# Moving the per-step output-weight multiply of the attention heads from the Vector engine to GpSimd, beside the row scatter

A Trainium2 kernel in raw Bass, reviewed for correctness before it was run.

## The reference

~~~python
import numpy as np
import jax
import jax.numpy as jnp
def _softmax(x, axis=-1):
    return jax.nn.softmax(x, axis=axis)
def _gelu(x):
    return jax.nn.gelu(x, approximate=True)
def _silu(x):
    return jax.nn.silu(x)
def _sigmoid(x):
    return jax.nn.sigmoid(x)
def _layernorm(x, axis=-1, eps=1e-05):
    m = jnp.mean(x, axis=axis, keepdims=True)
    v = jnp.var(x, axis=axis, keepdims=True)
    return (x - m) / jnp.sqrt(v + eps)
def _scatter_add(tgt, idx, src, axis=0):
    return tgt.at[idx].add(src)
def _segment_sum(src, seg, n):
    return jax.ops.segment_sum(src, seg, n)
kernel_name = 'mk_xattn_ffn_d1_seqx_r4_112bde'
def setup_inputs(seed: int=0):
    np.random.seed(seed)
    _w = jnp.asarray
    def _rec_inputs():
        import jax
        import jax.numpy as jnp
        _rk = jax.random.key(seed)
        x = -0.0005207 + 1.001 * jax.random.normal(jax.random.fold_in(_rk, 1), (32, 128, 256), jnp.float32)
        _lenS = 128 - jax.random.randint(jax.random.fold_in(_rk, 7), (32,), 0, max(1, 128 // 4) + 1, jnp.int32)
        _lenS2 = 128 - jax.random.randint(jax.random.fold_in(_rk, 8), (32,), 0, max(1, 128 // 4) + 1, jnp.int32)
        _ctx_1024P = jax.random.normal(jax.random.fold_in(_rk, 11), (32, 16, 256), jnp.float32)
        _ctx_1024c = jax.random.dirichlet(jax.random.fold_in(_rk, 511), 0.3 * jnp.ones((16,), jnp.float32), (32, 128))
        _ctx_1024t = jnp.einsum('bsk,bkd->bsd', _ctx_1024c, _ctx_1024P)
        _ctx_1024t = _ctx_1024t * jax.lax.rsqrt(jnp.mean(jnp.square(_ctx_1024t)) + 1e-12) * 0.953939
        ctx_1024 = -0.000514642 + 1.00011 * (_ctx_1024t + 0.3 * jax.random.normal(jax.random.fold_in(_rk, 611), (32, 128, 256), jnp.float32))
        return (x, ctx_1024)
    x, ctx_1024 = _rec_inputs()
    def _L0_xattn_setup():
        import jax, jax.numpy as jnp
        import numpy as np
        B, S, E, NH = (1, 512, 256, 8)
        DH = E // NH
        EPS = 1e-06
        LN_EPS = 1e-05
        key = jax.random.key(seed)
        ks = jax.random.split(key, 8)
        q = jax.random.normal(ks[0], (B, S, E), dtype=jnp.float32)
        k = jax.random.normal(ks[1], (B, S, E), dtype=jnp.float32)
        v = jax.random.normal(ks[2], (B, S, E), dtype=jnp.float32)
        scale = 1.0 / np.sqrt(3 * E)
        igate_w = jax.random.normal(ks[3], (NH, 3 * E), dtype=jnp.float32) * scale
        igate_b = jax.random.normal(ks[4], (NH,), dtype=jnp.float32) * 0.1
        fgate_w = jax.random.normal(ks[5], (NH, 3 * E), dtype=jnp.float32) * scale
        fgate_b = jnp.linspace(3.0, 6.0, NH, dtype=jnp.float32)
        out_w = 1.0 + 0.1 * jax.random.normal(ks[6], (E,), dtype=jnp.float32)
        return {'q': q, 'k': k, 'v': v, 'igate_w': igate_w, 'igate_b': igate_b, 'fgate_w': fgate_w, 'fgate_b': fgate_b, 'out_w': out_w}
    _L0_xattn_all = _L0_xattn_setup()
    _L0_xattn_in = {k: v for k, v in _L0_xattn_all.items() if k in ('igate_w', 'igate_b', 'fgate_w', 'fgate_b', 'out_w')}
    del _L0_xattn_all
    def _L0_ffn_setup():
        import jax, jax.numpy as jnp
        import numpy as np
        TOP_K = 2
        key = jax.random.key(seed)
        ks = jax.random.split(key, 6)
        B, S, D, F, E = (2, 512, 256, 1024, 8)
        sd = 1.0 / np.sqrt(D)
        sf = 1.0 / np.sqrt(F)
        return {'x': jax.random.normal(ks[0], (B, S, D), jnp.float32), 'gate_w': jax.random.normal(ks[1], (D, E), jnp.float32) * sd, 'w1': jax.random.normal(ks[2], (E, D, F), jnp.float32) * sd, 'b1': jax.random.normal(ks[3], (E, F), jnp.float32) * 0.01, 'w2': jax.random.normal(ks[4], (E, F, D), jnp.float32) * sf, 'b2': jax.random.normal(ks[5], (E, D), jnp.float32) * 0.01}
    _L0_ffn_all = _L0_ffn_setup()
    _L0_ffn_in = {k: v for k, v in _L0_ffn_all.items() if k in ('gate_w', 'w1', 'b1', 'w2', 'b2')}
    del _L0_ffn_all
    return {'x': x, 'ctx_1024': ctx_1024, 'L0_xattn_igate_w': _L0_xattn_in['igate_w'], 'L0_xattn_igate_b': _L0_xattn_in['igate_b'], 'L0_xattn_fgate_w': _L0_xattn_in['fgate_w'], 'L0_xattn_fgate_b': _L0_xattn_in['fgate_b'], 'L0_xattn_out_w': _L0_xattn_in['out_w'], 'L0_ffn_gate_w': _L0_ffn_in['gate_w'], 'L0_ffn_w1': _L0_ffn_in['w1'], 'L0_ffn_b1': _L0_ffn_in['b1'], 'L0_ffn_w2': _L0_ffn_in['w2'], 'L0_ffn_b2': _L0_ffn_in['b2']}
def reference(x, ctx_1024, L0_xattn_igate_w, L0_xattn_igate_b, L0_xattn_fgate_w, L0_xattn_fgate_b, L0_xattn_out_w, L0_ffn_gate_w, L0_ffn_w1, L0_ffn_b1, L0_ffn_w2, L0_ffn_b2):
    import jax
    import jax.numpy as jnp
    def _L0_xattn_ref(q, k, v, igate_w, igate_b, fgate_w, fgate_b, out_w):
        import jax, jax.numpy as jnp
        import numpy as np
        B, S, E, NH = (1, 512, 256, 8)
        DH = E // NH
        EPS = 1e-06
        LN_EPS = 1e-05
        Bq, Sq, Eq = q.shape
        nh = igate_b.shape[0]
        dh = Eq // nh
        gi = jnp.concatenate([q, k, v], axis=-1)
        ig = (gi @ igate_w.T + igate_b).transpose(0, 2, 1)
        fg = (gi @ fgate_w.T + fgate_b).transpose(0, 2, 1)
        qh = q.reshape(Bq, Sq, nh, dh).transpose(0, 2, 1, 3)
        kh = k.reshape(Bq, Sq, nh, dh).transpose(0, 2, 1, 3)
        vh = v.reshape(Bq, Sq, nh, dh).transpose(0, 2, 1, 3)
        log_f = jax.nn.log_sigmoid(fg)
        cs = jnp.cumsum(log_f, axis=-1)
        diff = cs[..., :, None] - cs[..., None, :]
        mask = jnp.tril(jnp.ones((Sq, Sq), dtype=bool))
        log_fg_mat = jnp.where(mask, diff, -jnp.inf)
        log_D = log_fg_mat + ig[..., None, :]
        max_log_D = jnp.max(log_D, axis=-1, keepdims=True)
        D = jnp.exp(log_D - max_log_D)
        qk = jnp.einsum('bhsd,bhtd->bhst', qh, kh) / jnp.sqrt(jnp.float32(dh))
        C = qk * D
        normalizer = jnp.maximum(jnp.abs(C.sum(-1, keepdims=True)), jnp.exp(-max_log_D))
        h = jnp.einsum('bhst,bhtd->bhsd', C / (normalizer + EPS), vh)
        mean = h.mean(-1, keepdims=True)
        var = ((h - mean) ** 2).mean(-1, keepdims=True)
        hn = (h - mean) / jnp.sqrt(var + LN_EPS)
        hn = hn * out_w.reshape(nh, dh)[None, :, None, :]
        return hn.transpose(0, 2, 1, 3).reshape(Bq, Sq, Eq)
    def _L0_ffn_ref(x, gate_w, w1, b1, w2, b2):
        import jax, jax.numpy as jnp
        import numpy as np
        TOP_K = 2
        B, S, D = x.shape
        T = B * S
        xf = x.reshape(T, D)
        gate_scores = jax.nn.softmax(xf @ gate_w, axis=-1)
        topk_scores, topk_idx = jax.lax.top_k(gate_scores, TOP_K)
        topk_scores = topk_scores / jnp.sum(topk_scores, axis=-1, keepdims=True)
        h = jax.nn.gelu(jnp.einsum('td,edf->etf', xf, w1) + b1[:, None, :], approximate=False)
        y = jnp.einsum('etf,efd->etd', h, w2) + b2[:, None, :]
        tok = jnp.arange(T)
        y_sel = y[topk_idx.T, tok[None, :]]
        out = jnp.einsum('kt,ktd->td', topk_scores.T, y_sel)
        return out.reshape(B, S, D)
    x = x + _L0_xattn_ref(_layernorm(x, axis=-1), ctx_1024, ctx_1024, L0_xattn_igate_w, L0_xattn_igate_b, L0_xattn_fgate_w, L0_xattn_fgate_b, L0_xattn_out_w)
    x = x + _L0_ffn_ref(_layernorm(x, axis=-1), L0_ffn_gate_w, L0_ffn_w1, L0_ffn_b1, L0_ffn_w2, L0_ffn_b2)
    return x
_drawn_inputs = setup_inputs
def setup_inputs(seed=0):
    import zlib
    import numpy as np
    out = dict(_drawn_inputs(seed))
    spreads = {}
    factors = {'L0_xattn_igate_b': 64.0, 'L0_ffn_b1': 8.0, 'L0_ffn_b2': 8.0}
    for name, (base, spread) in spreads.items():
        noise = np.random.default_rng([zlib.crc32(name.encode()), seed]).standard_normal(out[name].shape)
        drawn = base * np.exp(spread * noise) if base else spread * noise
        out[name] = jnp.asarray(drawn.astype(out[name].dtype))
    for name, factor in factors.items():
        out[name] = (out[name] * factor).astype(out[name].dtype)
    return out
~~~

## The kernel before

This version passed the check below.

Parts that the change does not touch are left out, as marked.

~~~python
from contextlib import ExitStack
import concourse.bass as bass
from concourse import mybir
ALU = mybir.AluOpType
ACT = mybir.ActivationFunctionType
AX = mybir.AxisListType.X
F32 = mybir.dt.float32
F16 = mybir.dt.float16
BF16 = mybir.dt.bfloat16
I32 = mybir.dt.int32
P = 128
R = 2 * P
EPS = 1e-6
LN_EPS = 1e-5
BIG = 1e30
HUGE = 1e20
W_SCALE = 64.0
class Chain:
    def __init__(self, sem, per_step):
        self.sem, self.per_step, self.base, self.n = sem, per_step, 0, 0
    def begin(self, step, n=0):
        self.base, self.n = step * self.per_step, n
# ... lines 23 to 32 left out
def build(nc, x, ctx_in, igate_w, igate_b, fgate_w, fgate_b, out_w, gate_w, w1, b1, w2, b2, out):
    NB, S, D = x.shape
    NH = igate_b.shape[0]
    DH = D // NH
    HG = P // DH
    KC = D // P
    NE, _, F = w1.shape
    FC = F // P
    SB = 4
    NSTEP = NB // SB
    T = NB * S
    G = SB * NH
    QK_SCALE = float(DH) ** -0.5
    assert S == P and D == KC * P and NH == KC * HG and NSTEP % 2 == 0
    NT = (2 * T + NE * (R - 1)) // R
    NBIG = 2 * T // R
    NV = 2 * NE
    REGION = T + R
    PAD_ROW = NE * REGION
    TABLE = PAD_ROW + R
    ROW = D + P // 8
    F_TOK, F_REV, F_LESS, F_SECOND = D, D + 1, D + 2, D + 3
    LOOP_TURNS = (NBIG - 3) // 4
    EARLY = 13
    EARLY_STEPS = 5
    LATE = NT - EARLY
    LATE_BIG = NBIG - EARLY
    assert NT == NBIG + NE - 1 and R == 2 * P and NE % 2 == 0
    LOOP_FIRST = EARLY // 4
    assert EARLY_STEPS * SB * S * 2 // R - (NE - 1) >= EARLY and EARLY == 4 * LOOP_FIRST + 1
    HALVES = ((0, 0), (0, 1), (1, 0))
    DVE_NEXT, DVE_GATES, DVE_HERE, DVE_LAST, ACT_NEXT, ACT_HERE, ACT_LAST = 11, 2, 8, 8, 1, 1, 1
    DVE_CHOOSE, DVE_RECORDS = 9, 7
    DVE_SPLIT = 3
# ... lines 67 to 70 left out
    table = nc.dram_tensor("expert_rows", (TABLE, ROW), F32, kind="Internal").ap()
    w1_dram = w1.rearrange("e (k p) f -> (e k) p f", p=P)
    w2_dram = w2.rearrange("e (h c p) d -> (e h) p c d", h=2, p=P)
    NPIECE = NE * 4
    PW = 1024
    assert NPIECE == NB and F == PW and FC * D == 2 * PW
    with ExitStack() as ctx:
        def sb(name, shape, dt=F32):
            return ctx.enter_context(nc.sbuf_tensor(name, shape, dt))
        def sem(name):
            return ctx.enter_context(nc.semaphore(name))
# ... lines 82 to 90 left out
        E = sb("decay_slots", [P, SB, NH, P])
        Hs = sb("h_slots", [P, SB, NH, DH + 1])
        work = sb("work", [P, SB, D])
        stage = sb("weight_stage", [P, 2, PW])
        ident = sb("ident", [P, P])
# ... lines 96 to 106 left out
        parts = sb("three_parts", [3 * G, 2, 2, P], BF16)
        outw = sb("out_w_rows", [P, D])
        gbias = sb("gate_bias_rows", [P, 2, NH])
        wraw = E[0:2 * NH, 0, :, :].rearrange("p a c -> p (a c)")[:, 0:3 * D]
# ... lines 111 to 190 left out
        ps_s = ctx.enter_context(nc.psum_tensor("scores", [P, HG, 512], F32))
        ps_h = ctx.enter_context(nc.psum_tensor("pv", [P, 512], F32))
        ps_m = ctx.enter_context(nc.psum_tensor("gate_bank", [P, 512], F32))
        ps_x = ctx.enter_context(nc.psum_tensor("route_bank", [P, 512], F32))
        ps_t = ctx.enter_context(nc.psum_tensor("turn_bank", [P, 512], F32))
# ... lines 196 to 201 left out
        ps_tot = ps_x[:, 128:128 + NE]
        s_held = sem("held")
        s_const = sem("const_in")
        s_b2 = sem("b2_in")
# ... lines 206 to 241 left out
        s_xb = sem("xf_scale_ready")
        s_ho = sem("h_scaled")
        s_hw = sem("h_weighted")
        s_qn = sem("q_normed")
        s_vc = sem("v_ready")
# ... lines 247 to 288 left out
        SCATTERED = SB * 16
# ... lines 290 to 298 left out
        NEXT_LAST, LAST = divmod(NSTEP - 2, 2), divmod(NSTEP - 1, 2)
        SLOTS_FULL = [(EARLY_STEPS + 1 - n) // 2 for n in range(2)]
        SLOT = (R // P) * ROW
# ... lines 302 to 309 left out
        yo = [v_last[:, b * 2 * D:(b + 1) * 2 * D].rearrange("p (b d) -> p b d", d=D) for b in range(2)]
        yo += [work[:, 2 * b:2 * b + 2, :] for b in range(2)]
        low_homes = [xfn[:, :, :, :].rearrange("p a j w -> p (a j w)")[:, s * 1024:(s + 1) * 1024].bitcast(F16)
                     for s in range(2)]
# ... lines 314 to 316 left out
        NLOW = len(w1_low)
        ps_xt = ps_t
        ps_y = (ps_h, ps_m)
        FQ = FC // 4
# ... lines 321 to 353 left out
        with nc.Block() as block:
            @block.sync
            def _(sp):
                def consts():
                    sp.dma_start(gwr, gate_w.rearrange("(k p) e -> p k e", p=P)).then_inc(s_const, 16)
                    sp.dma_start(outw[:, :], out_w.partition_broadcast(P)).then_inc(s_const, 16)
                    for a, gate in ((0, igate_b), (1, fgate_b)):
                        sp.dma_start(graw[:, a, :], gate.partition_broadcast(P)).then_inc(s_const, 16)
                def weights(step, n):
                    g, half, q = number(step), n % 2, n // 2
                    if n >= 2 or some(step, 1):
                        sp.wait_ge(s_lo, g * 4 + (n - 1))
                        sp.sem_inc(s_held, 1)
                    dst = stage[:, half, :]
                    if half:
                        dst = dst.rearrange("p (c d) -> p c d", d=D)
                    sp.dma_start(dst, (w1_dram, w2_dram)[half][g * 2 + q]).then_inc(s_w[half], 16)
                def load_x(step):
                    g = number(step)
                    if some(step, 1):
                        sp.wait_ge(s_tq, g * SB)
                        sp.sem_inc(s_held, 1)
                    sp.dma_start(xin[:, :, :], xs_dram[g]).then_inc(s_x, 16)
                def load_ctx(step):
                    g = number(step)
                    if some(step, 1):
                        sp.wait_ge(s_tq, g * SB)
                        sp.sem_inc(s_held, 1)
                        sp.wait_ge(s_vm, g * 2)
                        sp.sem_inc(s_held, 1)
                    sp.dma_start(ctxb[:, :, :], ctx_dram[g]).then_inc(s_ctx, 16)
                def load_residual(step):
                    g = number(step)
                    if some(step, 1):
                        sp.wait_ge(s_xf, g * SB)
                        sp.sem_inc(s_held, 1)
                        sp.wait_ge(s_xo, g * 16)
                        sp.sem_inc(s_held, 1)
                    sp.dma_start(xres[:, :, :], xs_dram[g]).then_inc(s_xr, 16)
                def write_x1(step):
                    g = number(step)
                    sp.wait_ge(s_x1, g + 1)
                    sp.sem_inc(s_held, 1)
                    sp.dma_start(out_dram[g], xres[:, :, :]).then_inc(s_xo, 16)
                def body(last, step, nxt, after):
# ... lines 399 to 413 left out
                def clear(row):
                    sp.dma_start(table[row, :].rearrange("(b p) w -> p b w", p=P),
                                 zeros.unsqueeze(1).broadcast_to([P, R // P, ROW])).then_inc(s_clear, 16)
                def first_steps():
                    load_x(S0)
# ... lines 419 to 505 left out
            def _(pool):
                pool.sem_inc(s_af, FREE0)
                pool.memset(ident[:, :], 0.0).then_inc(s_c0, 1)
                pool.memset(tri[:, :], 1.0).then_inc(s_c0, 1)
# ... lines 510 to 513 left out
                pool.wait_ge(s_c0, 9)
                pool.affine_select(out=ident[:, :], in_=ident[:, :], compare_op=ALU.not_equal, fill=1.0,
                                   base=0, pattern=[[-1, P]], channel_multiplier=1).then_inc(s_cp, 1)
                pool.affine_select(out=tri[:, :], in_=tri[:, :], compare_op=ALU.is_ge, fill=0.0,
                                   base=0, pattern=[[1, P]], channel_multiplier=-1).then_inc(s_cp, 1)
                pool.affine_select(out=tri_s[:, :], in_=tri_s[:, :], compare_op=ALU.is_ge, fill=0.0,
                                   base=-1, pattern=[[1, P]], channel_multiplier=-1).then_inc(s_cp, 1)
                pool.memset(ones[:, :], 1.0).then_inc(s_cp, 1)
                pool.memset(low[:, :], -3e38).then_inc(s_cp, 1)
                pool.affine_select(out=never[:, :], in_=never[:, :], compare_op=ALU.is_ge, fill=-BIG,
                                   base=0, pattern=[[1, P]], channel_multiplier=-1).then_inc(s_cp, 1)
                for to, one in ((ident_h, 1.0), (minus_h, -1.0)):
                    pool.affine_select(out=to[:, :], in_=to[:, :], compare_op=ALU.not_equal, fill=one,
                                       base=0, pattern=[[-1, P]], channel_multiplier=1).then_inc(s_cp, 1)
                for n, (to, one) in enumerate(((pick, 1.0), (unpick, -1.0))):
                    for r in range(3):
                        if r:
                            pool.wait_ge(s_pick[n], r)
                        pool.affine_select(out=to[:, :], in_=to[:, :], compare_op=ALU.not_equal, fill=one,
                                           base=-G * r, pattern=[[-1, G]],
                                           channel_multiplier=1).then_inc(s_pick[n], 1)
                heads = meanw[:, :].rearrange("p (k e) -> p k e", k=HG)
                pool.affine_select(out=heads, in_=heads, compare_op=ALU.is_ge, fill=0.0, base=0,
                                   pattern=[[-DH, HG], [0, DH]], channel_multiplier=1).then_inc(s_mean, 1)
                pool.wait_ge(s_mean, 1)
                pool.affine_select(out=heads, in_=heads, compare_op=ALU.is_ge, fill=0.0, base=DH - 1,
                                   pattern=[[DH, HG], [0, DH]], channel_multiplier=-1).then_inc(s_cp, 1)
                for p in range(2):
                    pool.memset(vaug[:, p, :, :, DH:DH + 1], 1.0).then_inc(s_cp, 1)
                pool.iota(it_rev[:, :, :], [[0, SB], [-1, NE]], base=NE, channel_multiplier=0).then_inc(s_cp, 1)
                pool.iota(it_base[:, :], [[REGION, NE]], base=0, channel_multiplier=0).then_inc(s_cp, 1)
                pool.iota(tile_i[:, :], [[1, LATE]], base=0, channel_multiplier=0).then_inc(s_cp, 1)
                pool.memset(split_i[:, 0:LATE_BIG - 1], 0.0).then_inc(s_cp, 1)
                pool.iota(split_i[:, LATE_BIG - 1:LATE], [[1, NE // 2], [0, 2]], base=0,
                          channel_multiplier=0).then_inc(s_cp, 1)
                pool.memset(second_i[:, 0:LATE_BIG + 1], 0.0).then_inc(s_cp, 1)
                pool.iota(second_i[:, LATE_BIG + 1:LATE], [[0, NE // 2 - 1], [-P, 2]], base=P,
                          channel_multiplier=0).then_inc(s_cp, 1)
                pool.iota(past_i[:, :], [[P, R // P]], base=1, channel_multiplier=1).then_inc(s_cp, 1)
                for p in range(2):
                    pool.memset(xfn[:, p, :, D:ROW], 0.0).then_inc(s_cp, 1)
                def scatter(step):
                    g = number(step)
                    if some(step, 2):
                        for done in s_sc[step[1]]:
                            pool.wait_ge(done, step[0] * SCATTERED)
                            pool.sem_inc(s_held, 1)
                    else:
                        pool.wait_ge(s_cp, 21)
                    pool.iota(xfn[:, step[1], :, F_TOK].bitcast(I32), [[S, SB]], base=g * SB * S,
                              channel_multiplier=1).then_inc(s_tok, 1)
                    pool.wait_ge(s_tok, g + 1)
                    pool.wait_ge(s_rec, g + 1)
                    pool.sem_inc(s_held, 1)
                    for j in range(SB):
                        for k in range(2):
                            if j:
                                pool.wait_ge(s_sc[step[1]][k], step[0] * SCATTERED + j * 16)
                                pool.sem_inc(s_held, 1)
                            pool.indirect_dma_start(
                                table, bass.IndirectOffsetOnAxis(ap=sloti[:, step[1], j, k:k + 1], axis=0),
                                xfn[:, step[1], j, :], None, bounds_check=TABLE - 1,
                                oob_is_err=False).then_inc(s_sc[step[1]][k], 16)
                def body(last, step, nxt, after):
                    if last is not None:
                        scatter(last)
                def first_steps():
                    scatter(S0)
                first_steps()
                run_steps(body, pool)
                def add_rows(tr):
                    k = tr.slot(-1)
                    for b in range(tr.rows(-1) // P):
                        pool.wait_ge(s_y, tr.t * 2 + (Y0 - 1 + b))
                        pool.sem_inc(s_held, 1)
                        pool.indirect_dma_start(out_rows, bass.IndirectOffsetOnAxis(ap=ids[:, k, b:b + 1], axis=0),
                                                yo[k][:, b, :], None, bounds_check=T - 1, oob_is_err=False,
                                                compute_op=ALU.add).then_inc(s_add, 16)
                    halves = max(tr.t - NBIG, 0) if isinstance(tr.t, int) else 0
                    pool.wait_ge(s_add, tr.t * (16 * 2) - 16 * halves)
                    pool.sem_inc(s_af, 1)
                def turn(tr, first, left):
                    add_rows(tr)
                pool.wait_ge(s_pv, (NSTEP - 1) * SB)
                pool.memset(zeros, 0.0).then_inc(s_zero, 1)
                pool.wait_ge(s_xo, 16 * EARLY_STEPS)
                for n in range(1, 3):
                    add_rows(Turn(0, n))
                scatter(NEXT_LAST)
                for n in range(3, 7):
                    add_rows(Turn(0, n))
                scatter(LAST)
                for n in range(7, EARLY):
                    add_rows(Turn(0, n))
                pool.wait_ge(s_xo, 16 * NSTEP)
                late_turns(pool, turn)
            @block.scalar
            def _(act):
                act.preload_act_table_set("natural_log_exp_and_others")
                for o, gate in ((0, igate_w), (NH, fgate_w)):
                    for r in range(HG):
                        act.dma_start(wraw[o + KC * r:o + KC * r + KC, :], gate[r::HG, :]).then_inc(s_const, 16)
                act.dma_start(b1raw, b1.rearrange("e (c p) -> (e c) p", p=P)).then_inc(s_const, 16)
                def rsqrt_guess(var, ln, y, chain, ready, done, count):
                    act.wait_ge(ready, count)
                    chain.link(act, act.activation(ln, var, ACT.Ln))
                    act.activation(y, ln, ACT.Exp, scale=-0.5).then_inc(done, 1)
                def next_guess(step):
                    c_an.begin(number(step))
# ... lines 623 to 687 left out
                def h_out(step, j):
# ... lines 689 to 693 left out
                    act.activation(Hs[:, j, :, :], h, ACT.Copy)
                    act.activation(work[:, j, :].rearrange("p (h e) -> p h e", h=NH), h[:, :, 0:DH],
                                   ACT.Square).then_inc(s_hev, 1)
                def h_guess(step):
# ... lines 698 to 997 left out
            def _(pe):
# ... lines 999 to 1025 left out
                def decay_args(step, j, r):
# ... lines 1027 to 1032 left out
                    pe.matmul(ps_t[:, :], parts[:, step[1], 0, :],
                              pick[:, first:first + HG].unsqueeze(2).broadcast_to([3 * G, HG, P]),
                              start=True, stop=False)
                    for u in range(HG):
                        pe.matmul(ps_t[:, u * P:(u + 1) * P],
                                  unpick[:, first + u:first + u + 1].broadcast_to([3 * G, P]),
                                  parts[:, step[1], 1, :], start=False, stop=False)
                    pe.matmul(ps_t[:, :], ident_h[:, :], never[:, :].unsqueeze(1).broadcast_to([P, HG, P]),
                              start=False, stop=True).then_inc(s_ar, 1)
                def gates(step):
# ... lines 1043 to 1064 left out
                def turn_max(step):
                    g = number(step)
                    pe.wait_ge(s_run, g + 1)
                    pe.sem_inc(s_held, 1)
                    pe.transpose(ps_ab, runs[2 * G:, 1, :], ident[2 * G:3 * G, 2 * G:3 * G]).then_inc(s_ab, 1)
                def scores(step, j):
# ... lines 1071 to 1083 left out
                def stream(n):
                    for _ in range(n):
                        pe.matmul(ps_h[:, :], ident_h[:, :], never[:, :].unsqueeze(1).broadcast_to([P, SB, P]),
                                  start=True, stop=True)
                def stream_between(step, n):
# ... lines 1089 to 1119 left out
                def times_v(step, j):
# ... lines 1121 to 1123 left out
                    for u in range(KC):
                        for k in range(HG):
                            h = u * HG + k
                            if k % 2 == 0:
                                pe.matmul(ps_h[:, P + P + 16:512], ident_h[:, :],
                                          never[:, 0:120].unsqueeze(1).broadcast_to([P, 2, 120]), start=True, stop=True)
                            ins = pe.matmul(ps_h[:, h * (DH + 1):(h + 1) * (DH + 1)], E[:, j, k * KC + u, :],
                                            vaug[:, step[1], j, h, :], start=True, stop=True)
# ... lines 1132 to 1406 left out
                def expert_of(t):
                    return pe.value_load(exi[0:1, bass.ds(t, 1)], min_val=0, max_val=NE - 1)
                def tile_turn(tr, first, left, beside=()):
                    beside = iter(tuple(beside) + (None,) * 8)
                    def routing():
                        op = next(beside)
                        if op is not None:
                            op[0](*op[1:])
# ... lines 1415 to 1437 left out
                previous = expert = coming = None
                pe.sem_inc(s_l2, L20)
                sixth, last = NEXT_LAST, LAST
                scores(last, 3)
# ... lines 1442 to 1462 left out
            def _(dve):
# ... lines 1464 to 1468 left out
                def stats(c, src, parts, mean_var, var_eps, ready):
                    for j in range(SB):
                        c.inc(dve.bn_stats(parts[:, j, :], src[:, j, :]))
                    c.wait(dve)
                    dve.sem_inc(s_held, 1)
                    for j in range(SB):
                        c.inc(dve.bn_aggr(mean_var[:, j, :], parts[:, j, :]))
# ... lines 1476 to 1490 left out
                def gate_bias(step):
# ... lines 1492 to 1494 left out
                    dve.wait_ge(s_gt, g + 1)
                    bias = gbias[:, :, :].rearrange("p a h -> p (a h)").unsqueeze(1).broadcast_to([P, SB, 2 * NH])
                    c_dg.link(dve, dve.scalar_tensor_tensor(
                        out=gs[:, :, :, :].rearrange("p j a h -> p j (a h)"),
# ... lines 1499 to 1508 left out
                def next_a(step):
# ... lines 1510 to 1514 left out
                    c_dg.inc(dve.tensor_copy(csb[:, :], ps_cs))
                    gates_i = gs[:, :, 0, :].unsqueeze(1).broadcast_to([P, 3, SB, NH])
                    sums = ps_cs.rearrange("p (j h) -> p j h", j=SB).unsqueeze(1).broadcast_to([P, 3, SB, NH])
                    dve.tensor_tensor(acol[:, :, :].rearrange("p r (j h) -> p r j h", j=SB), gates_i, sums,
                                      ALU.subtract).then_inc(s_a, 1)
                def running_max(step):
# ... lines 1521 to 1525 left out
                    dve.tensor_copy(runs[:, 0, :], ps_aT).then_inc(s_ac, 1)
                    dve.tensor_tensor_scan(runs[:, 1, :], ps_aT, low[:, :].broadcast_to([3 * G, P]), -3e38, ALU.max,
                                           ALU.max).then_inc(s_run, 1)
                def split(step):
# ... lines 1530 to 1570 left out
                def h_norm(step):
# ... lines 1572 to 1574 left out
                    dve.wait_ge(s_en, g + 1)
                    sq = work[:, :, :].rearrange("p j (h e) -> p (j h) e", h=NH)
                    c.inc(dve.tensor_reduce(ssq[:, :], sq, AX, ALU.add))
                    rows = Hs[:, :, :, DH]
# ... lines 1579 to 1589 left out
                def h_scaled(step):
                    g, c = number(step), c_dh
                    c.begin(g, 5)
                    sq = work[:, :, :].rearrange("p j (h e) -> p (j h) e", h=NH)
                    dve.wait_ge(s_hy, g + 1)
                    refine(c, hv[:, :], hy[:, :], ht[:, :])
                    h = Hs[:, :, :, :].rearrange("p j h e -> p (j h) e")[:, :, 0:DH]
                    dve.tensor_tensor(sq, h, hy[:, :].unsqueeze(2).broadcast_to([P, G, DH]), ALU.mult).then_inc(s_ho, 1)
                    c.end()
                def h_weighted(step):
                    dve.wait_ge(s_ho, number(step) + 1)
                    dve.tensor_tensor(work[:, :, :], work[:, :, :],
                                      outw[:, :].unsqueeze(1).broadcast_to([P, SB, D]), ALU.mult).then_inc(s_hw, 1)
                def x1_of(step):
                    g = number(step)
                    dve.wait_ge(s_hw, g + 1)
                    dve.wait_ge(s_xr, (g + 1) * 16)
                    dve.tensor_tensor(xres[:, :, :], xres[:, :, :], work[:, :, :], ALU.add).then_inc(s_x1, 1)
                def x1_stats(step):
                    g, c = number(step), c_dl
# ... lines 1610 to 1620 left out
                def wide(ap):
                    return ap.unsqueeze(2).broadcast_to([P, SB, NE])
                def choose(step):
                    g, c = number(step), c_cho
# ... lines 1625 to 1646 left out
                def records(step):
# ... lines 1648 to 1656 left out
                    c.link(dve, dve.tensor_tensor(rsum[:, :, :], ps_rank.rearrange("p (j e) -> p j e", j=SB),
                                                  fill[:, :].unsqueeze(1).broadcast_to([P, SB, NE]), ALU.add))
                    c.inc(dve.tensor_tensor(fill[:, :], fill[:, :], ps_tot, ALU.add))
                    for k in range(2):
# ... lines 1661 to 1665 left out
                def early_list():
# ... lines 1667 to 1676 left out
                    c.link(dve, dve.tensor_tensor_scan(end1[:, :], nt1f[:, :], zero1[:, :], 0.0, ALU.add, ALU.add))
                    jw, ew, nw = jf1[:, :].unsqueeze(2), end1[:, :].unsqueeze(1), nt1f[:, :].unsqueeze(1)
                    jw, ew, nw = (a.broadcast_to([P, EARLY, NE]) for a in (jw, ew, nw))
                    c.inc(dve.tensor_tensor(start1[:, :], end1[:, :], nt1f[:, :], ALU.subtract))
                    c.link(dve, dve.tensor_tensor(cmp1, jw, ew, ALU.is_ge))
# ... lines 1682 to 1696 left out
                def constants():
# ... lines 1698 to 1701 left out
                        c_cd.inc(dve.tensor_copy(gbias[:, a, :].rearrange("p (k u) -> p k u", u=KC),
                                                 graw[:, a, :].rearrange("p (u k) -> p k u", u=KC)))
                    c_cd.inc(dve.tensor_copy(b1T[:, :, :], ps_x[:, 256:256 + NE * FC].rearrange("p (e c) -> p e c", e=NE)))
                    c_cd.inc(dve.tensor_copy(revidx[:, :, :], it_rev[:, :, :]))
                    c_cd.inc(dve.tensor_copy(ebase[:, :], it_base[:, :]))
                    c_cd.inc(dve.tensor_copy(fill[:, :], it_base[:, :]))
                    c_cd.wait(dve)
                    c_cd.link(dve, dve.tensor_tensor(wgr[:, KC:2 * KC, :], wgr[:, KC:2 * KC, :],
                                                     wgr[:, 2 * KC:3 * KC, :], ALU.add))
                    c_cd.link(dve, dve.tensor_scalar(wg[:, 0, :, :], wgr[:, 0:2 * KC, :], W_SCALE, None, ALU.mult))
                    c_cd.link(dve, dve.scalar_tensor_tensor(out=wg[:, 1, :, :], in0=wgr[:, 0:2 * KC, :], scalar=W_SCALE,
                                                            in1=wg[:, 0, :, :], op0=ALU.mult, op1=ALU.subtract))
                    c_cd.link(dve, dve.tensor_scalar(gw[:, 0, :, :], gwr, W_SCALE, None, ALU.mult))
                    c_cd.link(dve, dve.scalar_tensor_tensor(out=gw[:, 1, :, :], in0=gwr, scalar=W_SCALE,
                                                            in1=gw[:, 0, :, :], op0=ALU.mult, op1=ALU.subtract))
                    dve.sem_inc(s_cd, 1)
                def body(last, step, nxt, after):
                    if last is not None:
                        x1_norm(last)
                    if step is not None:
                        c_of(step, 2)
                    if after is not None:
                        next_stats(after)
                    if nxt is not None:
                        weights_low(nxt, 0)
                    if after is not None:
                        next_norm(after)
                    if step is not None:
                        c_of(step, 3)
                    if nxt is not None:
                        next_a(nxt)
                        weights_low(nxt, 1)
                        running_max(nxt)
                        split(nxt)
                        max_log_decay(nxt)
                    if step is not None:
                        h_norm(step)
                    if nxt is not None:
                        weights_low(nxt, 2)
                    if step is not None:
                        h_scaled(step)
                        h_weighted(step)
                    if last is not None:
                        choose(last)
                    if after is not None:
                        gate_bias(after)
                    if nxt is not None:
                        c_of(nxt, 0)
                    if after is not None:
                        log_f(after)
                    if step is not None:
                        x1_of(step)
                    if nxt is not None:
                        c_of(nxt, 1)
                        weights_low(nxt, 3)
                    if nxt is not None and after is None:
                        early_counts()
                        early_list()
                        c_of(nxt, 2)
                    if step is not None:
                        x1_stats(step)
                    if last is not None:
                        records(last)
                def first_steps():
                    next_stats(S0)
                    next_norm(S0)
                    weights_low(S0, 0)
                    constants()
                    weights_low(S0, 1)
                    gate_bias(S0)
                    next_stats(S1)
                    log_f(S0)
                    next_a(S0)
                    next_norm(S1)
                    running_max(S0)
                    split(S0)
                    weights_low(S0, 2)
                    max_log_decay(S0)
                    c_of(S0, 0)
                    next_stats(S2)
                    weights_low(S0, 3)
                    c_of(S0, 1)
                    gate_bias(S1)
                    weights_low(S1, 0)
                    next_norm(S2)
                    c_of(S0, 2)
                    log_f(S1)
                    next_a(S1)
                    c_of(S0, 3)
                    weights_low(S1, 1)
                    running_max(S1)
                    split(S1)
                    weights_low(S1, 2)
                    max_log_decay(S1)
                    h_norm(S0)
                    h_scaled(S0)
                    h_weighted(S0)
                    c_of(S1, 0)
                    x1_of(S0)
                    gate_bias(S2)
                    weights_low(S1, 3)
                    x1_stats(S0)
                    c_of(S1, 1)
                    x1_norm(S0)
                    weights_low(S2, 0)
                    log_f(S2)
                    next_stats(S3)
                    next_a(S2)
                    c_of(S1, 2)
                    next_norm(S3)
                    running_max(S2)
                    c_of(S1, 3)
                    split(S2)
                    weights_low(S2, 1)
                    weights_low(S2, 2)
                    h_norm(S1)
                    max_log_decay(S2)
                    h_scaled(S1)
                    h_weighted(S1)
                    x1_of(S1)
                    c_of(S2, 0)
                    choose(S0)
                    gate_bias(S3)
                    x1_stats(S1)
                    c_of(S2, 1)
                    weights_low(S2, 3)
                    log_f(S3)
                    records(S0)
                first_steps()
                run_steps(body, dve)
                def late_list0():
                    c = c_tl
                    big, small, late = slice(0, NE), slice(NE, NV), slice(EARLY, NT)
                    lim2 = lim[:, late]
                    dve.tensor_copy(ends[:, :], fill[:, :]).then_inc(s_end, 1)
                    c.inc(dve.tensor_copy(jf[:, :], tile_i[:, :]))
                    c.inc(dve.tensor_copy(splitf[:, :], split_i[:, :]))
                    c.inc(dve.tensor_copy(secondf[:, :], second_i[:, :]))
                    c.inc(dve.memset(zer, 0.0))
                    c.link(dve, dve.tensor_tensor(cntf[:, big], fill[:, :], base2[:, :], ALU.subtract))
                    c.link(dve, dve.tensor_scalar(cnti[:, big], cntf[:, big], float(P - 1), None, ALU.add))
                    c.inc(dve.tensor_scalar(toti[:, big], cnti[:, big], P.bit_length() - 1, None,
                                            ALU.logical_shift_right))
                    c.link(dve, dve.tensor_scalar(toti[:, small], cnti[:, big], R.bit_length() - 1, None,
                                                  ALU.logical_shift_right))
                    c.inc(dve.tensor_copy(ntf[:, big], toti[:, small]))
                    c.link(dve, dve.tensor_copy(totf[:, big], toti[:, big]))
                    c.inc(dve.scalar_tensor_tensor(out=ntf[:, small], in0=ntf[:, big], scalar=-2.0, in1=totf[:, big],
                                                   op0=ALU.mult, op1=ALU.add))
                def late_list1():
                    c = c_tl
                    big, small, late = slice(0, NE), slice(NE, NV), slice(EARLY, NT)
                    lim2 = lim[:, late]
                    c.inc(dve.tensor_copy(basef[:, big], base2[:, :]))
                    c.inc(dve.scalar_tensor_tensor(out=basef[:, small], in0=ntf[:, big], scalar=float(R),
                                                   in1=base2[:, :], op0=ALU.mult, op1=ALU.add))
                    for span in (big, small):
                        c.inc(dve.tensor_copy(stopf[:, span], fill[:, :]))
                    c.inc(dve.memset(stopf[:, NV:NV + 1], 0.0))
                    c.link(dve, dve.memset(basef[:, NV:NV + 1], float(PAD_ROW)))
                    c.inc(dve.tensor_tensor(dstopf[:, 0:NV], stopf[:, 1:NV + 1], stopf[:, 0:NV], ALU.subtract))
                    c.inc(dve.tensor_tensor(deltaf[:, 0:NV], basef[:, 1:NV + 1], basef[:, 0:NV], ALU.subtract))
                    c.link(dve, dve.tensor_tensor_scan(endf[:, 0:NV], ntf[:, 0:NV], zer[:, 0:NV], 0.0, ALU.add, ALU.add))
                    c.link(dve, dve.tensor_scalar(over[:, :], endf[:, NE - 1:NE], float(LATE_BIG), 0.0, ALU.subtract,
# ... lines 1866 to 1869 left out
                    c.link(dve, dve.tensor_tensor(jf[:, :], jf[:, :], lastf[:, :], ALU.subtract))
                    jw = jf[:, :].unsqueeze(2).broadcast_to([P, LATE, NV])
                    ew, nw = (a[:, 0:NV].unsqueeze(1).broadcast_to([P, LATE, NV]) for a in (endf, ntf))
                    c.link(dve, dve.tensor_tensor(cmpf[:, :, :], jw, ew, ALU.is_ge))
                    c.inc(dve.tensor_tensor(wide_t, cmpf[:, :, :], nw, ALU.mult))
                    c.link(dve, dve.tensor_reduce(exf[:, :], cmpf[:, :, :], AX, ALU.add))
                    c.link(dve, dve.tensor_reduce(pastf[:, :], wide_t, AX, ALU.add))
                def late_list2():
                    c = c_tl
                    big, small, late = slice(0, NE), slice(NE, NV), slice(EARLY, NT)
                    lim2 = lim[:, late]
                    sw, dw = (a[:, 0:NV].unsqueeze(1).broadcast_to([P, LATE, NV]) for a in (dstopf, deltaf))
                    c.link(dve, dve.tensor_tensor(wide_t, cmpf[:, :, :], sw, ALU.mult))
                    c.link(dve, dve.tensor_tensor(cmpf[:, :, :], cmpf[:, :, :], dw, ALU.mult))
# ... lines 1884 to 1927 left out
                def gate_rows(tr, expert):
# ... lines 1929 to 1939 left out
                    if tr.rows(-1) < R:
                        dve.sem_inc(s_yb, 1)
                        dve.wait_ge(s_y, tr.t * 2 + (Y0 - 1))
                        dve.sem_inc(s_y, 1)
                def turn(tr, first, left, beside=()):
                    if first:
                        row_fields(tr, 0)
# ... lines 1947 to 1949 left out
                    if left > 1:
# ... lines 1951 to 1953 left out
                        row_fields(tr, 1)
                    for routing in beside:
                        routing[0](*routing[1:])
                    if left > 0:
# ... lines 1958 to 1963 left out
                def start_of(t):
                    return dve.value_load(exi[0:1, bass.ds(t, 1)], min_val=0, max_val=NE - 1)
                dve.sem_inc(s_y, Y0)
                sixth, last = NEXT_LAST, LAST
                x1_norm(sixth)
# ... lines 1969 to 1974 left out
                h_scaled(last)
                h_weighted(last)
                x1_of(last)
                for q in range(4):
                    split_gelu(Turn(0, 0), q)
# ... lines 1980 to 1998 left out
_INS = ["x", "ctx_1024", "L0_xattn_igate_w", "L0_xattn_igate_b", "L0_xattn_fgate_w", "L0_xattn_fgate_b",
        "L0_xattn_out_w", "L0_ffn_gate_w", "L0_ffn_w1", "L0_ffn_b1", "L0_ffn_w2", "L0_ffn_b2"]
def kernel(**inputs):
# ... lines 2002 to 2006 left out
    for name in _INS:
        a = np.ascontiguousarray(inputs[name])
        arrays[f"in_{name}"] = a
        args.append(nc.dram_tensor(f"in_{name}", a.shape, mybir.dt.from_np(a.dtype), kind="ExternalInput").ap())
    shape = arrays["in_x"].shape
    args.append(nc.dram_tensor("out_rows", shape, F32, kind="ExternalOutput").ap())
# ... lines 2013 to 2016 left out
~~~

## The change

The multiply of the normed head rows by `out_w` is an elementwise pass over a `[P, SB, D]` tile on the busy Vector engine. The change gives it to GpSimd, which is mostly idle apart from row scatters. GpSimd weights steps 0 and 1 in its prologue and each later loop step inside `scatter(last, step)`, just before the last quarter of the scatter; the final step stays on the Vector engine. The existing semaphores `s_ho` and `s_hw` carry the hand-over in both directions, and `x1_of(S1)` moves later in the Vector prologue to cover the latency.

~~~diff
--- before.py
+++ after.py
@@ -551,9 +551,14 @@
                           channel_multiplier=0).then_inc(s_cp, 1)
                 pool.iota(past_i[:, :], [[P, R // P]], base=1, channel_multiplier=1).then_inc(s_cp, 1)
                 for p in range(2):
                     pool.memset(xfn[:, p, :, D:ROW], 0.0).then_inc(s_cp, 1)
-                def scatter(step):
+                def h_weighted(step):
+                    pool.wait_ge(s_ho, number(step) + 1)
+                    pool.sem_inc(s_held, 1)
+                    pool.tensor_tensor(work[:, :, :], work[:, :, :],
+                                       outw[:, :].unsqueeze(1).broadcast_to([P, SB, D]), ALU.mult).then_inc(s_hw, 1)
+                def scatter(step, beside=None):
                     g = number(step)
                     if some(step, 2):
                         for done in s_sc[step[1]]:
                             pool.wait_ge(done, step[0] * SCATTERED)
@@ -565,8 +570,10 @@
                     pool.wait_ge(s_tok, g + 1)
                     pool.wait_ge(s_rec, g + 1)
                     pool.sem_inc(s_held, 1)
                     for j in range(SB):
+                        if j == SB - 1 and beside is not None:
+                            h_weighted(beside)
                         for k in range(2):
                             if j:
                                 pool.wait_ge(s_sc[step[1]][k], step[0] * SCATTERED + j * 16)
                                 pool.sem_inc(s_held, 1)
@@ -575,10 +582,12 @@
                                 xfn[:, step[1], j, :], None, bounds_check=TABLE - 1,
                                 oob_is_err=False).then_inc(s_sc[step[1]][k], 16)
                 def body(last, step, nxt, after):
                     if last is not None:
-                        scatter(last)
+                        scatter(last, step)
                 def first_steps():
+                    h_weighted(S0)
+                    h_weighted(S1)
                     scatter(S0)
                 first_steps()
                 run_steps(body, pool)
                 def add_rows(tr):
@@ -1739,9 +1748,8 @@
                     if nxt is not None:
                         weights_low(nxt, 2)
                     if step is not None:
                         h_scaled(step)
-                        h_weighted(step)
                     if last is not None:
                         choose(last)
                     if after is not None:
                         gate_bias(after)
@@ -1794,9 +1802,8 @@
                     weights_low(S1, 2)
                     max_log_decay(S1)
                     h_norm(S0)
                     h_scaled(S0)
-                    h_weighted(S0)
                     c_of(S1, 0)
                     x1_of(S0)
                     gate_bias(S2)
                     weights_low(S1, 3)
@@ -1816,12 +1823,11 @@
                     weights_low(S2, 2)
                     h_norm(S1)
                     max_log_decay(S2)
                     h_scaled(S1)
-                    h_weighted(S1)
-                    x1_of(S1)
                     c_of(S2, 0)
                     choose(S0)
+                    x1_of(S1)
                     gate_bias(S3)
                     x1_stats(S1)
                     c_of(S2, 1)
                     weights_low(S2, 3)
~~~

## The check

The check is the build for the chip, then a run in the instruction-level simulator with its race detector on. The run must end, and the outputs must be finite and agree with the reference within bounds. The ways it can end:

A. it passes
B. a data race: two accesses to the same memory (SBUF, PSUM or DRAM) that nothing orders, a PSUM bank conflict among them
C. a semaphore race: a wait that different increments can meet, or an increment or clear that is not ordered with a wait and can change what the wait sees
D. deadlock or hang: instructions wait on each other for ever, whether the build finds the cycle, the simulator stops, or the run times out
E. NaN or inf turns up in an output or on the way
F. wrong values: finite, but they differ from the reference by more than the check allows
G. a read of memory that was never written or still holds another tile's data, or an access out of bounds
H. the build refuses the kernel: no space, an operand or instruction that the hardware rules do not allow, or a check of the builder such as low-precision accumulation
I. the chip stops the program with an error

## The review, before the run

**Step numbering.** NB=32 and SB=4 give NSTEP=8. The Vector prologue finishes `x1_norm(S0)`, `choose(S0)`, `records(S0)`, `x1_stats(S1)` and `c_of(S2, 1)`. The first loop body is therefore last=1, step=2, nxt=3, after=4. The final body is last=5, step=6, nxt=7. GpSimd agrees: its prologue scatters S0, its bodies scatter 1 to 5, and its tail scatters NEXT_LAST and LAST.

**Increments of `s_hw`.** GpSimd gives steps 0 and 1 in `first_steps` and 2 to 6 in the bodies. The Vector tail keeps `h_weighted(last)` for step 7. That makes 8 increments, the right total. The one Vector increment follows its own wait for 7 in `x1_of`, so two producers on one semaphore are ordered.

**Order of the hand-over in the loop: the place that deserves the least trust.**
- In the Vector body, `x1_of(step)` begins with `dve.wait_ge(s_hw, g + 1)`. `records(last)` is the final call of the same body, so the Vector engine cannot reach it before `x1_of(step)` completes.
- In the GpSimd body, `scatter(last, step)` executes `pool.wait_ge(s_rec, g + 1)` with g = number(last) before its `j` loop. It calls `h_weighted(beside)` only at `j == SB - 1`.
- The line that raises `s_rec` is not shown. However, `s_rec` is the only wait in `scatter` that can protect `sloti`. The slots come from `rsum`, which adds `fill` to `ps_rank` inside `records`. The increment therefore cannot precede `records(last)` in a version that passed the race detector.

**The first body with numbers.**
- After the prologues `s_ho`=2, `s_hw`=2 and `s_rec`=1.
- GpSimd finishes `scatter(S0)`, enters `scatter(S1, S2)` and waits for `s_rec` >= 2.
- The Vector engine does `h_scaled(S2)`, so `s_ho`=3, and later enters `x1_of(S2)`, which waits for `s_hw` >= 3.
- The third `s_hw` increment is behind the GpSimd wait. The second `s_rec` increment is behind the Vector wait.
- Neither wait can end. In the old version the Vector engine produced `s_hw` itself, so `scatter` could lag freely.

**Prologue.** `h_weighted(S0)` and `h_weighted(S1)` precede `scatter(S0)` on GpSimd. `records(S0)` comes after `x1_of(S1)`, so this pairing has no cycle. Moving `x1_of(S1)` behind `choose(S0)` depends on hidden PE and ScalarE order. A cycle there would end in the same way.

**`work`.** `h_scaled` writes it and raises `s_ho`; GpSimd waits for that and multiplies in place; `x1_of` waits for `s_hw`. All accesses are ordered. ScalarE's next write already had to wait for the residual add that reads `work`, and that add still comes last.

**`outw`.** The old Vector `h_weighted` read it with no wait of its own, so earlier Vector waits cover the load. GpSimd inherits that order through `s_ho`.

**Operands.** Everything is float32 in SBUF, the shape is `[P, SB, D]`, and the broadcast is the same as before. There is no PSUM operand on GpSimd for the build to refuse.

**Shared SBUF port.** The Trainium skill's SBUF page describes an exclusive lock on the port pair that Vector and GpSimd share, held for one instruction. It costs time and plays no part in the semaphore cycle.

**Numerics and NaN.** The multiply is the same. Outputs are not reached.

Chances: A 2%, B 2%, C 1%, D 92%, E 0.5%, F 0.5%, G 0.5%, H 1%, I 0.5%.

Forecast: D.

## The result

The version deadlocked.

~~~text
DeadlockException: Deadlock detected!
simulate(): machine quiescent with 46 timeline(s) still parked — deadlock:
  core 0 I-1109: parked on SemWait { wait: SyncWait { sync_type: semaphore, id: 186, ant_name: Some("records_ready"), wait_mode: sem_ge_imm, wait_value: Some(2), wait_reg: None }, receive_overhead_ns: 8 }
  core 0 I-158: parked on SemWait { wait: SyncWait { sync_type: semaphore, id: 124, ant_name: Some("weights_low"), wait_mode: sem_ge_imm, wait_value: Some(16), wait_reg: None }, receive_overhead_ns: 0 }
  core 0 I-18370: parked on SemWait { wait: SyncWait { sync_type: semaphore, id: 143, ant_name: Some("h_weighted"), wait_mode: sem_ge_imm, wait_value: Some(3), wait_reg: None }, receive_overhead_ns: 11 }
  core 0 I-2168: parked on SemWait { wait: SyncWait { sync_type: semaphore, id: 173, ant_name: Some("x1_ready"), wait_mode: sem_ge_imm, wait_value: Some(3), wait_reg: None }, receive_overhead_ns: 8 }
  core 0 I-2169: parked on DeviceAcquire { device: Engine { engine: Activation, component: WAIT_STAGE }, role: OTHER, parts: DeviceParts { mask: 65535, mode: 0 } }
  core 0 I-2171: parked on DeviceAcquire { device: Engine { engine: Activation, component: WAIT_STAGE }, role: OTHER, parts: DeviceParts { mask: 65535, mode: 0 } }
  core 0 I-2173: parked on DeviceAcquire { device: Engine { engine: Activation, component: WAIT_STAGE }, role: OTHER, parts: DeviceParts { mask: 65535, mode: 0 } }
  core 0 I-2175: parked on DeviceAcquire { device: Engine { engine: Activation, component: WAIT_STAGE }, role: OTHER, parts: DeviceParts { mask: 65535, mode: 0 } }
  core 0 I-2177: parked on DeviceAcquire { device: Engine { engine: Activation, component: WAIT_STAGE }, role: OTHER, parts: DeviceParts { mask: 65535, mode: 0 } }
  core 0 I-2179: parked on DeviceAcquire { device: Engine { engine: Activation, component: WAIT_STAGE }, role: OTHER, parts: DeviceParts { mask: 65535, mode: 0 } }
  core 0 I-6175: parked on DeviceAcquire { device: Engine { engine: PE, component: WAIT_STAGE }, role: OTHER, parts: DeviceParts { mask: 65535, mode: 0 } }
  core 0 I-6175: parked on SemWait { wait: SyncWait { sync_type: semaphore, id: 166, ant_name: Some("c_ready"), wait_mode: sem_ge_imm, wait_value: Some(14), wait_reg: None }, receive_overhead_ns: 29 }
  core 0 I-6176: parked on DeviceAcquire { device: Engine { engine: PE, component: WAIT_STAGE }, role: OTHER, parts: DeviceParts { mask: 65535, mode: 0 } }
  core 0 I-6177: parked on DeviceAcquire { device: Engine { engine: PE, component: WAIT_STAGE }, role: OTHER, parts: DeviceParts { mask: 65535, mode: 0 } }
[cut]
~~~

## The repair

A later version passed the same check. Against the failing version:

~~~diff
--- before.py
+++ after.py
@@ -565,35 +565,35 @@
                             pool.sem_inc(s_held, 1)
                     else:
                         pool.wait_ge(s_cp, 21)
                     pool.iota(xfn[:, step[1], :, F_TOK].bitcast(I32), [[S, SB]], base=g * SB * S,
                               channel_multiplier=1).then_inc(s_tok, 1)
                     pool.wait_ge(s_tok, g + 1)
                     pool.wait_ge(s_rec, g + 1)
                     pool.sem_inc(s_held, 1)
                     for j in range(SB):
-                        if j == SB - 1 and beside is not None:
-                            h_weighted(beside)
                         for k in range(2):
+                            if j == SB - 1 and k == 1 and beside is not None:
+                                h_weighted(beside)
                             if j:
                                 pool.wait_ge(s_sc[step[1]][k], step[0] * SCATTERED + j * 16)
                                 pool.sem_inc(s_held, 1)
                             pool.indirect_dma_start(
                                 table, bass.IndirectOffsetOnAxis(ap=sloti[:, step[1], j, k:k + 1], axis=0),
                                 xfn[:, step[1], j, :], None, bounds_check=TABLE - 1,
                                 oob_is_err=False).then_inc(s_sc[step[1]][k], 16)
                 def body(last, step, nxt, after):
                     if last is not None:
-                        scatter(last, step)
+                        scatter(last, None if nxt == LAST else nxt)
                 def first_steps():
                     h_weighted(S0)
                     h_weighted(S1)
-                    scatter(S0)
+                    scatter(S0, S2)
                 first_steps()
                 run_steps(body, pool)
                 def add_rows(tr):
                     k = tr.slot(-1)
                     for b in range(tr.rows(-1) // P):
                         pool.wait_ge(s_y, tr.t * 2 + (Y0 - 1 + b))
                         pool.sem_inc(s_held, 1)
                         pool.indirect_dma_start(out_rows, bass.IndirectOffsetOnAxis(ap=ids[:, k, b:b + 1], axis=0),
                                                 yo[k][:, b, :], None, bounds_check=T - 1, oob_is_err=False,
~~~

## Which parts matter

Each of these was run through the same check:

- only the part of the repair at lines 574 to 577 (from `if j == SB - 1 and beside is not None:`) of the failing version: deadlocked, as before
- only the part of the repair at lines 586 to 586 (from `scatter(last, step)`) of the failing version: deadlocked, as before
- only the part of the repair at lines 590 to 590 (from `scatter(S0)`) of the failing version: failed with a data race ("RaceCondition: Single-core race (core 0) / READ(work) without proper synchronization with prior op WRITE(work) which is Activation instruction #216, but this READ is only synchronized with Activation instructions through #214. / Prior Instruction I-2172 : ACT Activation out=[dt.float32@work_set:[[1024, 128], [1, 256]]] in=[dt.float32@pv_set:[[512, 128], [33, 8], [1, 32]], 0, 1, 0] func=ActivationFunctionType.Square  update:S[h_in_sbuf]++1")
- the repair without its part at lines 574 to 577 (from `if j == SB - 1 and beside is not None:`) of the failing version: passed the check
- the repair without its part at lines 586 to 586 (from `scatter(last, step)`) of the failing version: failed with a data race ("RaceCondition: Single-core race (core 0) / READ(work) without proper synchronization with prior op WRITE(work) which is Activation instruction #216, but this READ is only synchronized with Activation instructions through #214. / Prior Instruction I-2172 : ACT Activation out=[dt.float32@work_set:[[1024, 128], [1, 256]]] in=[dt.float32@pv_set:[[512, 128], [33, 8], [1, 32]], 0, 1, 0] func=ActivationFunctionType.Square  update:S[h_in_sbuf]++1")
- the repair without its part at lines 590 to 590 (from `scatter(S0)`) of the failing version: deadlocked, as before

## Why

**The cycle.** Two queues each hold the increment that the other is waiting for.

- **GpSimd.** In code order, `scatter(last, step)` first reaches `pool.wait_ge(s_rec, g + 1)`, with g taken from `last`. Only later, inside the `j` loop, does it reach `h_weighted(beside)`, which raises `s_hw` for `step`.
- **Vector.** In code order, `body` first reaches `x1_of(step)`, which begins with `dve.wait_ge(s_hw, g + 1)`. Only later does it reach `records(last)`, its final call, which must raise `s_rec`; that increment is in lines left out.

**First body: last = 1, step = 2, nxt = 3.** The prologues leave `s_rec` at 1 and `s_hw` at 2.

- GpSimd waits for `s_rec` >= 2, printed as `records_ready` with `wait_value: Some(2)`.
- Vector waits for `s_hw` >= 3, printed as `h_weighted` with `wait_value: Some(3)`.
- The third `s_hw` increment stands behind GpSimd's wait. The second `s_rec` increment stands behind Vector's wait.

Other parked waits agree, if each call gives one increment.

- `c_of` has 10 calls in the Vector prologue and 3 in the body before `x1_of(step)`. The missing 14th, `c_of(nxt, 1)`, is the next call.
- `weights_low` has 12 and 3. The missing 16th, `weights_low(nxt, 3)`, follows it.
- `x1_ready` >= 3 needs `x1_of(S2)` itself.

These waiters are followers, not part of the cycle.

**The repair.** It moves the multiply one scatter earlier.

- `scatter(S0, S2)` gives step 2. Its `s_rec` wait is for `records(S0)`, which ends the Vector prologue, and the `s_ho` wait of the multiply is for `h_scaled(S2)`, which comes before `x1_of(S2)`, so the wait in `x1_of(S2)` can be met.
- `scatter(last, None if nxt == LAST else nxt)` lets the scatter of step n carry step n + 2. `records(n)` then ends the body before the one whose `x1_of` needs the result.
- The count is 0, 1 and 2 in the prologue, 3 to 6 in the bodies, and 7 in the Vector tail, 8 in all. The `None` keeps GpSimd from multiplying step 7 a second time. Dropping that guard alone was not run.

**What the part runs decide.**

- The `scatter(S0)` line and the `scatter(last, step)` line are both needed, and together they suffice: the repair without the `k == 1` part passed.
- The body line alone still deadlocks. Nothing issues step 2's multiply, so `s_hw` cannot reach 3 before `x1_of(S2)`, while the third increment (step 3's) still lies behind `s_rec` >= 2.
- The prologue line alone ended in a data race on `work` in place of the deadlock. The body then repeats `h_weighted(S2)`, whose wait for `s_ho` >= 3 is already met, so nothing orders it with ScalarE's next `Square` into `work`. The message does not name the reading instruction, so that reader is an inference. The repair without its body line gives the same race.
- Moving the call between the two scatters of `j == SB - 1` has nothing to do with the fault. The call remains behind the `s_rec` wait, and that part alone deadlocks.

The two needed lines cure the ordering and do not merely silence the check, because every `s_hw` wait now has an increment that can arrive. The later place of `x1_of(S1)` in the Vector prologue is not the cause: the stop came at the wait for 3, after the wait for 2 had been met, and the passing version keeps it.

**Not settled.** No run tried `h_weighted(beside)` ahead of the `s_rec` wait in the same body. By code order that would also break the cycle; not run.

## On a chip

The fault would hang a chip too: both queues run in order and neither semaphore can reach its value, so the execute would end in a timeout. This rests on the code and on the Trainium skill's page on debugging hangs, which lists an unsatisfiable set of semaphore waits as a usual cause; no chip run is shown.

## The review in hindsight

The review was right, in both the letter and the cause. The deciding step was to set the two queues side by side in code order. GpSimd "executes `pool.wait_ge(s_rec, g + 1)` with g = number(last) before its `j` loop", while `records(last)` is the final call of the Vector body and comes after `x1_of(step)`.

It then put numbers on the first body, `s_rec` >= 2 against `s_hw` >= 3. Those are the two values the tool printed for `records_ready` and `h_weighted`.

The line that raises `s_rec` was left out. The review closed that gap by argument: `s_rec` is the only wait in `scatter` that can protect `sloti`, so its increment cannot precede `records(last)`. The result bears this out.

It also separated the prologue from the loop. It found no cycle where `h_weighted(S0)` and `h_weighted(S1)` precede `scatter(S0)`, and the stop did come in the first body. The move of `x1_of(S1)` was left as a residual doubt, and the wait for 3 shows that it was passed.

## What to carry to other kernels

When work moves from one engine's queue to another, list every wait that now stands ahead of it in the new queue. For each, ask whether its increment comes, on the other engine, after the wait for the moved work. A balanced total of increments proves nothing about this: here all 8 were present in the code and the first loop body still stopped. When the cure is to issue the work a step earlier, change the peeled prologue and the loop body together. Here the body change alone still deadlocked, and the prologue change alone ended in a data race.
